# A change to a kernel

A Trainium2 kernel in raw Bass. Each change is traced through the code before it is run; then its result is given, and at the end why.

## The inputs

The reference program's inputs, by name, type and shape:

~~~text
L0_attn_hidden_states: float32 [4, 256, 256]
L0_attn_position_ids: int32 [4, 256]
L0_attn_q_w: float32 [256, 256]
L0_attn_k_w: float32 [256, 256]
L0_attn_v_w: float32 [256, 256]
L0_attn_o_w: float32 [256, 256]
L0_attn_W1: float32 [32, 8, 8]
L0_attn_b1: float32 [32, 1, 8]
L0_attn_ttt_norm_weight: float32 [32, 8]
L0_attn_ttt_norm_bias: float32 [32, 8]
L0_attn_ttt_lr_weight: float32 [32, 1, 256]
L0_attn_ttt_lr_bias: float32 [32, 1]
L0_attn_learnable_token_idx: float32 [16]
L0_attn_post_norm_weight: float32 [256]
L0_attn_post_norm_bias: float32 [256]
L0_ffn_router_gate: float32 [8, 256]
L0_ffn_expert_gate_up: float32 [8, 256, 256]
L0_ffn_expert_down: float32 [8, 128, 256]
~~~

## The kernel

This version passes the check below. Parts that the changes do not touch are left out, as marked.

~~~python
import concourse.bass as bass
from concourse import mybir
from contextlib import ExitStack
F32 = mybir.dt.float32
U32 = mybir.dt.uint32
ALU = mybir.AluOpType
ACT = mybir.ActivationFunctionType
AX = mybir.AxisListType
P = 128
B, L, HS = 4, 256, 256
NH, HD, K = 32, 8, 16
NG = 8
GT = L // NG
KC = HS // P
HH = P // HD
C1 = HD + 1
NE, NI = 8, 128
NF = 2 * B
NS = NF * NE // 2
SLOTS = [0, 3, 5, 5, 5, 5, 5, 4]
SMALL_WIDTHS = dict(ident=P, gam_row=HS, w0=C1 * HD, gam=HD, bet=HD, lrb=1, lti=K, inv=K, bet_row=HS, iota=NE, bmask=4,
                    cmask=4, mask_tok=GT, mask_last=GT, post_w=KC, post_b=KC, sel=P)
# ... lines 23 to 27 left out
EPS, EPS_IN = 1e-6, 1e-5
F32R = mybir.dt.float32r
TOP = 0xFFFFF000
BR = P + 1
# ... lines 32 to 37 stand in the diff
        def sem(name):
            return ctx.enter_context(nc.semaphore(name))
        bank = [ctx.enter_context(nc.psum_tensor(f"bank{i}", [P, 512], F32)) for i in range(8)]
        x_bt = sb("x_bt", [P, NG, HS])
        small = sb("small", [P, SMALL_N])
        wkv = sb("wkv", [P, 2, KC, HS])
        wq = sb("wq", [P, KC, HS])
        wo = sb("wo", [P, KC, HS])
        wlrt = sb("wlrt", [P, KC, RT])
        gup_hi = sb("gup_hi", [P, KC, NE, 2 * NI])
        gup_lo = sb("gup_lo", [P, KC, NE, 2 * NI])
        down = sb("down", [P, NE, HS])
# ... lines 50 to 53 left out
        ident, bmask, cmask, mask_tok, mask_last, iota, inv, lti = (
            part(k) for k in ("ident", "bmask", "cmask", "mask_tok", "mask_last", "iota", "inv", "lti"))
        sel = small[0:4, SMALL["sel"][0]:SMALL["sel"][0] + P]
        gam_row, bet_row = part("gam_row"), part("bet_row")
        gam, bet, w0, lrb = part("gam"), part("bet"), part("w0"), part("lrb")
        post_w, post_b = part("post_w"), part("post_b")
        xn = sb("xn", [P, NG, HS])
# ... lines 61 to 67 stand in the diff
        stats = sb("stats", [P, NG, 6])
        mv = sb("mv", [P, NG, 2])
        std_in = sb("std_in", [P, NG])
        rstd_in = sb("rstd_in", [P, NG])
        nmean = sb("nmean", [P, 3])
        wt = sb("wt", [P, KC, HS])
# ... lines 74 to 76 left out
        tok = sb("tok", [P, K])
        ntok = sb("ntok", [P, 1])
        mask = sb("mask", [P, GT])
        mask2 = sb("mask2", [P, GT])
        g2 = sb("g2", [P, HD])
        xkT = sb("xkT", [P, KC, NG, P])
        xqT = sb("xqT", [P, KC, B, L])
        xqm = sb("xqm", [P, 2, KC, B, 4, GT])
        KP = sb("KP", [P, 2, C1, GT])
# ... lines 86 to 96 stand in the diff
        sxx = sb("sxx", [P, K])
        sv = sb("sv", [P, 2, K])
        cs = sb("cs", [P, 2, K])
        hb = sb("hb", [P, 2, K * HD])
        W = bank[3][:, P:P + HD * C1]
        x_ps = bank[3][:, 0:P]
        sgb = bank[3][:, 200:200 + HD * GT].rearrange("p (d t) -> p d t", d=HD)
        rr = bank[3][:, 456:456 + 2 * K].rearrange("p (r t) -> p r t", t=K)
        sgT = sb("sgT", [P, HS])
        sgpad = sb("sgpad", [P, 2, NH, B, HD])
        dW = sb("dW", [P, C1 * HD])
        A = sb("A", [P, 2, 4, KC * B * GT])
        wblk = sb("wblk", [P, 2, B * KC, P])
        mx = sb("mx", [P, NF, 8])
        mi = sb("mi", [P, NF, 8], U32)
        mif = bank[3][:, 488:488 + 2 * NF].rearrange("p (f k) -> p f k", k=2)
        gap = sb("gap", [P, NF])
# ... lines 114 to 123 stand in the diff
        xqb = sb("xqb", [P, 2, B, HS])
        zc = x_bt[:, :, :].rearrange("p (u b) c -> p u (b c)", u=2)
        yn = xn[:, :, :].rearrange("p (u b) c -> p u b c", u=2)
        biasr = xn[0:4, :, :].rearrange("p (u b) c -> p u (b c)", u=2)
        x_tok = xkT[:, :, :, :].rearrange("p k j t -> p (k j t)").rearrange("p (f c) -> p f c", c=HS)
# ... lines 129 to 136 stand in the diff
        osd = sb("osd", [P, B])
        ors = sb("ors", [P, B])
        yT = xqm[:, :, :, :, :, :].rearrange("p u k j b t -> p u k j b t")
        def flat(a):
# ... lines 141 to 154 stand in the diff
        block = ctx.enter_context(nc.Block())
        def f_bank(f):
            return (2, 6, 4, 5, 3, 7, 0, 1)[f]
        def y_rows(f, k):
# ... lines 159 to 162 left out
        def _(sp):
            sp.dma_start(x_bt[0:P // 2, 0, :], x_bt_d[0:P // 2, 0, :]).then_inc(S_["x_0"], 16)
            sp.dma_start(small[:, 0:EARLY_N], small_d[:, 0:EARLY_N]).then_inc(S_["small"], 16)
            sp.dma_start(x_bt[:, 1:4, :], x_bt_d[:, 1:4, :]).then_inc(S_["x_a"], 16)
            sp.dma_start(x_bt[:, 4:8, :], x_bt_d[:, 4:8, :]).then_inc(S_["x_b"], 16)
            sp.dma_start(wq[:, :, :], wq_d).then_inc(S_["wq"], 16)
            for k in range(KC):
                sp.dma_start(gup[k], gup_d[:, k]).then_inc(S_[f"gup{k}"], 16)
            sp.wait_ge(S_["zero_w"], 1)
            sp.dma_start(bass.AP(wblk_d, 0, [[P, P], [BR * P, B * KC], [1, P]]), wblk[:, 0, :, :]).then_inc(S_["zero_d"], 16)
            sp.dma_start(down[:, :, :], down_d).then_inc(S_["down"], 16)
            sp.dma_start(wo[:, :, :], wo_d).then_inc(S_["wo"], 16)
            sp.wait_ge(S_["zero_d"], 16)
            def save_w(j):
                sp.wait_ge(S_["wrow"], j + 1)
                if j:
                    sp.wait_ge(S_["w_loaded"], 16 * j)
                sp.dma_start(bass.AP(wblk_d, 0, [[HD * P + HD, P], [P, HD], [1, HD]]),
                             wrow[:, 0:HD * HD].rearrange("p (c d) -> p c d", d=HD)).then_inc(S_["w_saved"], 16)
            def load_w(j):
                sp.wait_ge(S_["w_saved"], 16 * (j + 1))
                if j >= 2:
                    sp.wait_ge(S_["z0"], j - 1)
                sp.dma_start(wblk[:, j % 2, :, :],
                             bass.AP(wblk_d, 0, [[P, P], [BR * P, B * KC], [1, P]])).then_inc(S_["w_loaded"], 16)
            def save_b(j):
                if j:
                    sp.wait_ge(S_["b_saved"], 64 * j)
                else:
                    sp.wait_ge(S_["xnT"], 5)
# ... lines 193 to 198 stand in the diff
            for j in range(NG):
                if j + 1 < NG:
                    save_w(j + 1)
                if j + 1 < NG:
# ... lines 203 to 208 stand in the diff
            for f in range(0, NF, 2):
                sp.wait_ge(S_["fin"], f + 2)
                sp.dma_start(out_d[:, f:f + 2, :], G[:, f:f + 2, :]).then_inc(S_["out"], 16)
            sp.wait_ge(S_["out"], 16 * NF // 2)
        @block.gpsimd
        def _(pool):
            mask_bc = mask[:, :].unsqueeze(1).broadcast_to([P, KC * B, GT])
            def mask_scores(j, i):
                pool.wait_ge(S_["scored"], 4 * j + i)
                scores = A[:, j % 2, i - 1, :].rearrange("p (h t) -> p h t", t=GT)
                pool.tensor_tensor(scores, scores, mask_bc, ALU.mult).then_inc(S_["masked"], 1)
# ... lines 220 to 239 left out
            def normalise_input(first, end, count):
                pool.wait_ge(S_["rin"], count)
                for j in range(first, end):
                    pool.tensor_scalar(xn[:, j, :], x_bt[:, j, :], mv[:, j, 0:1], rstd_in[:, j:j + 1],
                                       ALU.subtract, ALU.mult).then_inc(S_["xn"], 1)
            def bias_targets(j):
                pool.wait_ge(S_["pair_done"] if j else S_["pair0T"], j or 1)
# ... lines 247 to 249 left out
                pool.tensor_tensor(q, q, gb[:, :].unsqueeze(1).broadcast_to([P, GT, HD]), ALU.add).then_inc(S_["targets"], 1)
            def masked_queries(j):
                pool.wait_ge(S_["qchc"], 2 + 2 * (j // 4))
                if j >= 2:
                    pool.wait_ge(S_["sc"], 4 * (j - 1))
                for h in range(4):
# ... lines 256 to 266 stand in the diff
                    if u:
                        pool.wait_ge(S_["yn"], 2 * (k + 1))
                    pool.tensor_tensor(zg[:, k, :].rearrange("p (b c) -> p b c", c=HS),
                                       zc[:, u, 512 * k:512 * k + 512].rearrange("p (b c) -> p b c", c=HS),
                                       gam_row.unsqueeze(1).broadcast_to([P, 2, HS]), ALU.mult).then_inc(S_["zg"], 1)
            def pad_grads(j):
                pool.wait_ge(S_["sgT"], j + 1)
                if j >= 2:
                    pool.wait_ge(S_["z"], 2 * (j - 1))
                for hf in range(KC):
                    heads = slice(HH * hf, HH * hf + HH)
                    pool.tensor_tensor(sgpad[:, j % 2, heads, :, :],
# ... lines 279 to 281 left out
                                       ALU.mult).then_inc(S_["sgp"], 1)
            def residual(f):
                if f < 2:
                    pool.wait_ge(S_["osum"], f + 1)
                else:
                    pool.wait_ge(S_["yn"], 2 * B)
                pool.wait_ge(S_["res"], f + 1)
                pool.tensor_tensor(G[:, f, :], G[:, f, :], x_tok[:, f, :], ALU.add).then_inc(S_["fin"], 1)
# ... lines 290 to 293 left out
            def lower_tiles(first, end):
                pool.wait_ge(S_["hi"], 3)
                pool.tensor_tensor(xn_lo[:, :, first:end, :].bitcast(F32R), xnT[:, :, first:end, :], xn_hi[:, :, first:end, :],
                                   ALU.subtract).then_inc(S_["split"], 1)
# ... lines 298 to 304 left out
            def routes():
                pool.wait_ge(S_["rmax"], 1)
                pool.tensor_tensor(gap[:, :], mx[:, :, 0], mx[:, :, 1], ALU.subtract).then_inc(S_["gap"], 1)
            def route_weights():
                pool.wait_ge(S_["onehot"], 2)
                pool.wait_ge(S_["s12"], 2)
                for k in range(2):
                    link(pool.tensor_tensor(oh[:, k, :, :], oh[:, k, :, :],
                                            s12[:, k, :].unsqueeze(2).broadcast_to([P, NF, NE]), ALU.mult))
                pool.tensor_tensor(wexp[:, :, :], oh[:, 0, :, :], oh[:, 1, :, :], ALU.add).then_inc(S_["wx"], 1)
            bias_targets(0)
            normalise_input(4, 8, 3)
            bias_targets(1)
            pool.wait_ge(S_["small2"], 16)
# ... lines 319 to 329 stand in the diff
                mask_scores(0, i)
            def query_bias(n):
                pool.wait_ge(S_["rowsc"], 4)
                for i in range(n, n + 2):
                    rows = xqb[:, i // B, i % B, :]
                    pool.tensor_tensor(rows, rows, bet_row, ALU.add).then_inc(S_["xqb"], 1)
            def first_half_rows():
                for k in range(2):
                    pool.wait_ge(S_["zr"], k + 1)
                    pool.wait_ge(S_["zg"], k + 1)
                    rows = o[:, k, :].rearrange("p (a d) -> p a d", d=HD)
                    link(pool.tensor_tensor(rows, rows, zr[:, k, :].unsqueeze(2).broadcast_to([P, 64, HD]), ALU.mult))
                    pool.wait_ge(S_["xqb"], 2 * B)
# ... lines 343 to 382 left out
        def _(act):
            act.dma_start(x_bt[P // 2:P, 0, :], x_bt_d[P // 2:P, 0, :]).then_inc(S_["x_0"], 16)
# ... lines 385 to 393 left out
            def normalise_early():
                act.wait_ge(S_["nmean"], 1)
                for j in range(1, 4):
                    act.activation(xn[:, j, :], x_bt[:, j, :], ACT.Identity, bias=nmean[:, j - 1:j]).then_inc(S_["xc"], 1)
                act.wait_ge(S_["rin"], 2)
                for j in range(1, 4):
                    act.wait_ge(S_["xc"], j)
                    act.activation(xn[:, j, :], xn[:, j, :], ACT.Copy, scale=rstd_in[:, j:j + 1]).then_inc(S_["xna"], 1)
            def xn_out0():
                act.wait_ge(S_["xnT"], 1)
                act.copy(xnT[:, :, 0, :], bank[4][:, 0:KC * P].rearrange("p (k t) -> p k t", k=KC)).then_inc(S_["xnTc"], 1)
            def xn_out(banks, count, first, end):
                for k in range(KC):
                    act.wait_ge(S_["xnT"], count + k)
                    act.copy(xnT[:, k, first:end, :].rearrange("p j t -> p (j t)"),
                             bank[banks[k]][:, 0:P * (end - first)]).then_inc(S_["xnTc"], 1)
            def keys_out(n, banks, first, end):
                for hf in range(KC):
                    act.wait_ge(S_["kch"], 2 * n + hf + 1)
                    act.copy(xkT[:, hf, first:end, :].rearrange("p j t -> p (j t)"),
                             bank[banks[hf]][:, P * (first % 4):P * (first % 4) + P * (end - first)]).then_inc(S_["kchc"], 1)
            def queries_out(u):
                for hf in range(KC):
                    act.wait_ge(S_["qch"], 2 * u + hf + 1)
                    act.copy(xqT[:, hf, :, P * u:P * u + P].rearrange("p b (j t) -> p j b t", t=GT),
                             bank[hf][:, :].rearrange("p (j b t) -> p j b t", j=4, b=B)).then_inc(S_["qchc"], 1)
            def rates(n, first, end):
# ... lines 421 to 423 left out
                act.activation(sig[:, GT * first:GT * end], eta[:, GT * first:GT * end], ACT.Sigmoid,
                               bias=lrb).then_inc(S_["sig"], 1)
            def query_rows(u):
                for i in range(2 * u, 2 * u + 2):
                    act.wait_ge(S_["rows"], i + 1)
                    act.copy(xqb[:, u, :, P * (i % 2):P * (i % 2) + P],
                             bank[4 + 2 * (i % 2)][:, :].rearrange("p (b c) -> p b c", b=B)).then_inc(S_["rowsc"], 1)
            def high_half(n):
                act.wait_ge(S_["top"], n + 1)
                act.copy(splits[n][1].bitcast(F32R), tops[n]).then_inc(S_["hi"], 1)
            def scores_out(j, i):
                act.wait_ge(S_["sc"], 4 * j + i)
                act.activation(A[:, j % 2, i - 1, :], bank[2][:, 0:256], ACT.Identity,
                               bias=one[:, 0:1]).then_inc(S_["scored"], 1)
            def step_std(n):
                act.wait_ge(S_["vrc"], n + 1)
# ... lines 440 to 463 stand in the diff
                if u:
                    act.wait_ge(S_["zv"], 2)
                views = (zsq.rearrange("p w (k h d) -> p (w k) h d", k=2, d=HD),
                         x_bt[:, 4 * u:4 * u + 4, :].rearrange("p b (h d) -> p b h d", d=HD))
                for view, func in zip(views, (ACT.Square, ACT.Copy)):
                    for k in range(2):
                        if func == ACT.Square:
                            act.wait_ge(S_["z"], 8 * u + 6 + k + 1)
                        act.activation(view[:, :, HH * k:HH * k + HH, :].rearrange("p b h d -> p h b d"),
                                       bank[k][:, :].rearrange("p (h b d) -> p h b d", b=B, d=HD), func
                                       ).then_inc(S_["zc"], 1)
            def norm_z(u):
                for k in range(2):
                    act.wait_ge(S_["zv"], 2 * u + k + 1)
                    act.activation(zs[:, k, :], zv[:, k, :], ACT.Sqrt, bias=eps[:, 0:1], scale=1.0 / HD).then_inc(S_["zs"], 1)
# ... lines 479 to 483 left out
            def post_rows(f):
                act.wait_ge(S_["yTp"], f + 1)
                for k in range(KC):
                    act.activation(yT[:, f // B, k, :, f % B, :],
                                   y_rows(f, k).rearrange("p (j t) -> p j t", t=GT), ACT.Identity,
                                   scale=post_w[:, k:k + 1], bias=post_b[:, k:k + 1]).then_inc(S_["yTa"], 1)
# ... lines 490 to 492 left out
            preload_sqrt(0)
            input_std(1, 1, 4)
            normalise_early()
            step_std(0)
            input_std(2, 4, 8)
            xn_out((2, 4), 2, 1, 4)
            keys_out(0, (0, 1), 0, 4)
            step_std(1)
            xn_out((2, 4), 4, 4, 8)
            high_half(0)
# ... lines 503 to 525 stand in the diff
                slot += SLOTS[j]
                expert_slot(slots.pop(0))
                if j == 1:
                    scores_out(1, 1)
                    expert_slot(slots.pop(0))
                    scores_out(1, 2)
                else:
                    preload_sqrt(2 * j)
                    scores_out(j, 1)
                    step_std(2 * j)
# ... lines 536 to 542 left out
                    expert_slot(slots.pop(0))
                scores_out(j, 3)
                expert_slot(slots.pop(0))
                if j != 4:
                    scores_out(j, 4)
                if j > 1:
                    preload_sqrt(2 * j + 1)
                    step_std(2 * j + 1)
                if j == 4:
                    scores_out(j, 4)
                for i in slots:
                    expert_slot(i)
# ... lines 555 to 563 stand in the diff
            post_rows(5)
        @block.vector
        def _(v):
# ... lines 567 to 574 left out
            def input_stats(sem_name, first, end):
                v.wait_ge(S_[sem_name], 16 if first else 32)
# ... lines 577 to 582 left out
            def input_rstd(n, first, end):
                v.wait_ge(S_["std"], n + 1)
                v.reciprocal(rstd_in[:, first:end], std_in[:, first:end]).then_inc(S_["rin"], 1)
# ... lines 586 to 588 left out
            v.tensor_scalar(xn[:, 0, :], x_bt[:, 0, :], mv[:, 0, 0:1], rstd_in[:, 0:1],
                            ALU.subtract, ALU.mult).then_inc(S_["xn0"], 1)
# ... lines 591 to 594 left out
            v.tensor_tensor(W.rearrange("p (d c) -> p c d", c=C1), w0.rearrange("p (c d) -> p c d", d=HD),
                            wmean[:, :].unsqueeze(2).broadcast_to([P, C1, HD]), ALU.add).then_inc(S_["w"], 1)
            v.tensor_tensor(wrow[:, :].rearrange("p (c d) -> p c d", d=HD), w0.rearrange("p (c d) -> p c d", d=HD),
                            wmean[:, :].unsqueeze(2).broadcast_to([P, C1, HD]), ALU.add).then_inc(S_["wrow"], 1)
# ... lines 599 to 603 left out
            v.scalar_tensor_tensor(out=wt_heads, in0=wsum[:, :].unsqueeze(2).broadcast_to([P, KC * NH, HD]), scalar=-1.0 / HD,
                                   in1=wt_heads, op0=ALU.mult, op1=ALU.add).then_inc(S_["wt"], 1)
            def token_rates():
                link(v.tensor_tensor(tok[:, :], inv, lti, ALU.add))
                link(v.tensor_scalar(tok[:, :], tok[:, :], 0.0, None, ALU.max))
                v.tensor_scalar(ntok[:, :], tok[:, K - 1:K], -1.0 / HD, None, ALU.mult).then_inc(S_["tok"], 1)
                v.wait_ge(S_["tok"], 1)
            rows_out = bank[7][:, 0:NG * RT].rearrange("p (j e) -> p j e", e=RT)
            def rates_to_pairs(n, first, end):
                v.wait_ge(S_["eta"], n + 1)
                v.transpose(eta[:, GT * first:GT * end].rearrange("p (j t) -> p j t", t=GT),
                            rows_out[:, first:end, 0:NH]).then_inc(S_["etaT"], 1)
# ... lines 616 to 621 left out
            def group_to_pairs(ring, bk):
                keys_by_channel(ring, bk[:, 0:256])
                return targets_by_token(ring, bk[:, 256:512])
            def route_choices():
                v.wait_ge(S_["eta"], 2)
                logits = rows_out[:, :, NH:RT]
                for f in range(NF):
                    ins = v.max(mx[:, f, :], logits[:, f, :])
                ins.then_inc(S_["rmax"], 1)
                v.wait_ge(S_["rmax"], 1)
                for f in range(NF):
                    ins = v.max_index(mi[:, f, :], mx[:, f, :], logits[:, f, :])
                ins.then_inc(S_["rmax"], 1)
                v.wait_ge(S_["rmax"], 2)
                v.tensor_copy(mif, mi[:, :, 0:2]).then_inc(S_["rmax"], 1)
                v.wait_ge(S_["small2"], 16)
                v.wait_ge(S_["rmax"], 3)
                for k in range(2):
                    v.tensor_tensor(oh[:, k, :, :], iota.unsqueeze(1).broadcast_to([P, NF, NE]),
                                    mif[:, :, k:k + 1].broadcast_to([P, NF, NE]), ALU.is_equal).then_inc(S_["onehot"], 1)
            OPS = 17
            def minibatch(j, ring, m, fill, last=False):
# ... lines 644 to 659 left out
                v.tensor_tensor(pr1[:, :].rearrange("p (t d c) -> p t d c", d=HD, t=K),
                                kt.unsqueeze(2).broadcast_to([P, K, HD, C1]),
                                W.rearrange("p (d c) -> p d c", c=C1).unsqueeze(1).broadcast_to([P, K, HD, C1]),
                                ALU.mult).then_inc(chain, 1)
                if m == 0 and (not isinstance(j, int) or j):
                    v.wait_ge(S_["w_saved"], 16 * j)
                    v.wait_ge(S_["b_saved"], 64 * j)
                    v.tensor_copy(wrow[:, :].rearrange("p (c d) -> p d c", d=HD),
                                  W.rearrange("p (d c) -> p d c", c=C1)).then_inc(S_["wrow"], 1)
# ... lines 669 to 676 left out
                v.tensor_tensor(u, x, g2[:, :].unsqueeze(1).broadcast_to([P, K, HD]), ALU.mult).then_inc(chain, 1)
                v.tensor_tensor(pq, x, q, ALU.mult).then_inc(chain, 1)
                done(3)
                v.tensor_tensor(xx, x, xs, ALU.mult).then_inc(chain, 1)
                done(4)
                v.tensor_tensor(ux, x, u, ALU.mult).then_inc(chain, 1)
# ... lines 683 to 692 left out
                v.tensor_tensor(rs[:, :, :], rr, S[:, 1:3, :], ALU.mult).then_inc(chain, 1)
                v.tensor_tensor(rr, rr, sg_n.unsqueeze(1).broadcast_to([P, 2, K]), ALU.mult).then_inc(chain, 1)
# ... lines 695 to 697 left out
                v.tensor_tensor(aq, q, b3(rr[:, 0, :]), ALU.mult).then_inc(chain, 1)
                done(12)
                v.scalar_tensor_tensor(out=cs[:, :, :], in0=S[:, 0:2, :], scalar=-1.0 / HD,
                                       in1=rr[:, 1:2, :].broadcast_to([P, 2, K]),
                                       op0=ALU.mult, op1=ALU.mult).then_inc(chain, 1)
                v.tensor_tensor(sg_td, u, b3(rr[:, 1, :]), ALU.mult).then_inc(chain, 1)
                done(14)
                v.tensor_tensor(x, x, b3(cs[:, 1, :]), ALU.mult).then_inc(chain, 1)
# ... lines 706 to 715 left out
                v.tensor_tensor(pr2[:, :].rearrange("p (d c t) -> p d c t", c=C1, d=HD),
                                kp.unsqueeze(1).broadcast_to([P, HD, C1, K]),
                                sg.unsqueeze(2).broadcast_to([P, HD, C1, K]), ALU.mult).then_inc(S_["sg"], 1)
# ... lines 719 to 723 left out
                v.scalar_tensor_tensor(out=W, in0=dW[:, :], scalar=ntok[:, 0:1], in1=W,
                                       op0=ALU.mult, op1=ALU.add).then_inc(S_["w"], 1)
            def upper_half(n):
# ... lines 727 to 734 left out
                v.tensor_scalar(tops[n].bitcast(U32), full.bitcast(U32), TOP, None, ALU.bitwise_and).then_inc(S_["top"], 1)
            def group(j, ring, fills=lambda m, i: None, last=False):
                def next_pairs(i):
# ... lines 738 to 744 stand in the diff
                gradients_out(j)
            def gradients_out(j):
                if not isinstance(j, int) or j:
                    v.wait_ge(S_["sgp"], 2 * j)
                v.transpose(sgT[:, :].rearrange("p (h d) -> p d h", d=HD),
                            sgb[:, :, :].rearrange("p d t -> p (d t)")).then_inc(S_["sgT"], 1)
            def half_variance(u):
                for k in range(2):
                    v.wait_ge(S_["zc"], 4 * u + 2)
                    v.tensor_reduce(zv[:, k, :], zsq[:, k, :].rearrange("p (a d) -> p a d", d=HD), AX.X,
                                    ALU.add).then_inc(S_["zv"], 1)
            def first_half_factors():
                for k in range(2):
                    v.wait_ge(S_["zs"], k + 1)
                    v.reciprocal(zr[:, k, :], zs[:, k, :]).then_inc(S_["zr"], 1)
# ... lines 760 to 770 left out
            def second_half_rows(k):
                p0 = post_count
                v.wait_ge(S_["zs"], 3 + k)
# ... lines 774 to 782 left out
            def post_rows(f):
                v.wait_ge(S_["yTp"], f + 1 if f >= 4 else f // 2 * 2 + 2)
                for k in range(KC):
                    v.tensor_scalar(yT[:, f // B, k, :, f % B, :],
                                    y_rows(f, k).rearrange("p (j t) -> p j t", t=GT),
                                    post_w[:, k:k + 1], post_b[:, k:k + 1], ALU.mult, ALU.add).then_inc(S_["yTv"], 1)
            def half_normalise(u, k):
                v.wait_ge(S_["os"], 2 * u + k + 1)
                link(v.reciprocal(ors[:, 2 * k:2 * k + 2], osd[:, 2 * k:2 * k + 2]), S_["post0"], post_count)
                for b in range(2):
                    i = 2 * k + b
                    v.tensor_scalar(yn[:, u, i, :], o[:, k, HS * b:HS * b + HS], omv[:, i, 0:1], ors[:, i:i + 1],
                                    ALU.subtract, ALU.mult).then_inc(S_["yn"], 1)
# ... lines 796 to 802 stand in the diff
                if i == 0:
                    input_stats("x_a", 1, 4)
                    v.wait_ge(S_["var"], 2)
                    v.tensor_scalar(nmean[:, :], mv[:, 1:4, 0], -1.0, None, ALU.mult).then_inc(S_["nmean"], 1)
# ... lines 807 to 810 left out
                elif i == 1:
                    token_rates()
                    input_stats("x_b", 4, 8)
                    v.wait_ge(S_["sig"], 1)
                elif i == 3:
                    input_rstd(2, 4, 8)
            def second_fills(i):
                if i == 0:
                    v.wait_ge(S_["pair"], 1)
                    group_to_pairs(1, bank[6]).then_inc(S_["pair_done"], 1)
                elif i == 1:
# ... lines 822 to 824 left out
                elif i == 2:
                    rates_to_pairs(1, 1, NG)
# ... lines 827 to 829 left out
            rates_to_pairs(0, 0, 1)
            v.wait_ge(S_["keys0"], 1)
            minibatch(0, 0, 0, first_fills)
# ... lines 833 to 840 stand in the diff
                group(i + 2, 0)
                group(i + 3, 1)
            def first_half_a(m, i):
# ... lines 844 to 871 left out
        def _(pe):
# ... lines 873 to 889 left out
            def rates(first, end):
# ... lines 891 to 894 left out
                ins.then_inc(S_["eta"], 1)
            def pair_rows(j, bk):
                for hf in range(KC):
                    pe.transpose(bk[:, P * hf:P * hf + P], xkT[:, hf, j, :], ident)
                return target_rows(j, bk[:, 256:512])
            def target_rows(j, rows):
                for k in range(KC):
                    ins = pe.matmul(rows, xnT[:, k, j, :], wt[:, k, :], start=(k == 0), stop=(k == KC - 1))
                return ins
            def key_rows(j, rows):
# ... lines 905 to 930 stand in the diff
                    pe.wait_ge(S_["rowsc"], 2)
                else:
                    pe.wait_ge(S_["xnTc"], 5)
                    pe.wait_ge(S_["pair_done"], 1)
                for hf in range(KC):
# ... lines 936 to 977 stand in the diff
                if j == 0:
                    pe.wait_ge(S_["qchc"], 4)
                if j == 4:
                    pe.wait_ge(S_["zc"], 4)
                rows_j = slice(32 * (j % 4), 32 * (j % 4) + 32)
                for hf in range(KC):
                    for b in range(B):
                        ins = pe.matmul(bank[hf][rows_j, :].rearrange("p (h b d) -> p h b d", b=B, d=HD)[:, :, b, :],
                                        xqT[:, hf, b, GT * j:GT * j + GT], wblk[:, j % 2, KC * b + hf, :],
                                        start=(b == 0), stop=False, skip_group_check=True)
                ins.then_inc(S_["z0"], 1)
            def group_end(j):
                pe.wait_ge(S_["masked"], 4 * (j + 1))
                rows_j = slice(32 * (j % 4), 32 * (j % 4) + 32)
                for h in range(NH):
                    hf, r = divmod(h, HH)
                    q, c = r // 4, GT * (4 * hf + r % 4)
                    if r == 0:
                        pe.wait_ge(S_["sgp"], 2 * j + hf + 1)
# ... lines 997 to 1001 left out
            def half_bias(u):
                pe.wait_ge(S_["small2"], 16)
                pe.wait_ge(S_["b_saved"], 256 * (u + 1))
                for k in range(2):
                    pe.matmul(bank[k][:, :], sel, biasr[:, u, 512 * k:512 * k + 512],
                              start=False, stop=False, skip_group_check=True)
            def post_channels(f):
                pe.wait_ge(S_["yn"], f + 1)
                if f == 0:
                    pe.wait_ge(S_["scored"], 4 * NG)
                if f == 2:
                    pe.wait_ge(S_["yTv"], 4)
# ... lines 1014 to 1020 stand in the diff
            def project(f):
                if f < B:
                    pe.wait_ge(S_["yTv"], 8)
# ... lines 1024 to 1026 left out
                for k in range(KC):
                    ins = pe.matmul(bank[f_bank(f)][:, 256:512], yT[:, f // B, k, f % B].rearrange("p b t -> p (b t)"), wo[:, k, :],
# ... lines 1029 to 1045 left out
            target_rows(1, bank[6][:, 256:512]).then_inc(S_["pair"], 1)
# ... lines 1047 to 1049 left out
            pair_rows(2, bank[5]).then_inc(S_["pair"], 1)
            pe.wait_ge(S_["wq"], 16)
            channels(wq, (0, 1), 0, "qch")
            pe.wait_ge(S_["xnTc"], 5)
            pe.wait_ge(S_["etaT"], 1)
            rates(1, NG)
            query_rows(0)
# ... lines 1057 to 1067 stand in the diff
                slot += SLOTS[j]
                expert_slot(slots.pop(0))
                tile(j, 1)
# ... lines 1071 to 1076 stand in the diff
                tile(j, 3)
# ... lines 1078 to 1085 stand in the diff
                for i in slots:
                    expert_slot(i)
                if j % 4 == 3:
                    half_bias(j // 4)
            group_end(NG - 1)
            post_channels(2)
            post_channels(3)
# ... lines 1093 to 1100 stand in the diff
                for _ in range(count):
                    pe.matmul(bank[1][:, 0:256], pe_warm[:, 0:P], pe_warm[:, :], start=True, stop=True)
            pe.wait_ge(S_["zc"], 8)
            pe.wait_ge(S_["ov"], 3)
# ... lines 1105 to 1107 left out
            for f in range(4, NF):
                post_channels(f)
            for f in range(4, NF):
                project(f)
def kernel(**inputs):
# ... lines 1113 to 1123 left out
    gu = a["L0_ffn_expert_gate_up"].reshape(NE, KC, P, NI, 2).transpose(2, 1, 0, 4, 3).reshape(P, KC, NE, 2 * NI)
# ... lines 1125 to 1154 left out
~~~

## The check

Each version is built for the chip and then run in the instruction-level simulator with its race detector on. The run must end, and the outputs must be finite and agree with the reference within bounds. A version can fail by a data race, a semaphore race, a deadlock, NaN or inf, wrong values, a read of memory that it has not written, or a refusal by the build. The simulator fills memory that was never written with NaN and refuses most reads of bytes that still belong to an earlier tile. The race detector takes semaphore waits and drains, with what follows from them, as order. Queue order serves between TensorE's matmuls and transposes, except in the row-tile case below; on another engine it does not order a compute instruction's write after an earlier compute instruction's read, whatever the distance. It also counts as data races, when nothing orders them, two engines on one PSUM bank and 32-partition quadrant, reads included; two matmuls from different row tiles of one tiling mode into one bank and quadrant; and two Pool instructions in which different Q7 cores both read or both write the same 16 partitions, the cores being counted from each operand's start partition. A wait on an engine's compute instruction covers its earlier compute instructions. Most reads of SBUF or PSUM bytes last written under another tensor's name are refused, padding included.

## Change 1, to the kernel above

~~~diff
--- before.py
+++ after.py
@@ -32,6 +32,7 @@
 RT = NH + NE
 def build(nc, x_bt_d, small_d, wkv_d, wq_d, wlrt_d, gup_d, down_d, wo_d, out_d):
     wblk_d = nc.dram_tensor("w_blocks", [B * KC * BR, P], F32, kind="Internal")
+    share_d = nc.dram_tensor("shares", [NF * NE, P], F32, kind="Internal")
     with ExitStack() as ctx:
         def sb(name, shape, dt=F32):
             return ctx.enter_context(nc.sbuf_tensor(name, shape, dt))
@@ -61,7 +62,8 @@
         xnT = sb("xnT", [P, KC, NG, P])
         xn_hi = sb("xn_hi", [P, KC, NG, P])
         xn_lo = sb("xn_lo", [P, KC, NG, P])
-        xn_top = sb("xn_top", [P, KC * NG * P])
+        share = sb("share", [P, 2, NE, 2 * P])
+        xn_top = share[:, 1, :, :].rearrange("p e t -> p (e t)")
         eps_in = sb("eps_in", [P, 1])
         eps = sb("eps", [P, 1])
         one = sb("one", [P, 1])
@@ -86,11 +88,11 @@
         KT = sb("KT", [P, 2, GT, C1])
         QP = sb("QP", [P, 2, GT, HD])
         eta = sb("eta", [P, NG * GT])
-        sig = sb("sig", [P, NG * GT])
+        sig = eta
         wrow = sb("wrow", [P, C1 * HD])
         wmean = sb("wmean", [P, C1])
         pr1 = sb("pr1", [P, HD * K * C1])
-        pr2 = sb("pr2", [P, C1 * HD * K])
+        pr2 = pr1
         T = sb("T", [P, 5, HD * K])
         S = sb("S", [P, 3, K])
         rs = sb("rs", [P, 2, K])
@@ -114,10 +116,11 @@
         s12 = sb("s12", [P, 2, NF])
         oh = sb("oh", [P, 2, NF, NE])
         wexp = sb("wexp", [P, NF, NE])
-        gate = sb("gate", [P, 2, 2, NI])
-        upw = sb("upw", [P, 2, 2, NI])
-        hh = sb("hh", [P, 2, 2, NI])
-        hT = sb("hT", [P, 2, 2, P])
+        shareT = sb("shareT", [NF * NE, P])
+        gate = sb("gate", [P, 2, 2 * P])
+        up = sb("up", [P, 2, 2 * P])
+        gw = sb("gw", [P, 2 * P])
+        hT = sb("hT", [P, 2, 2 * P])
         G = sb("G", [P, NF, HS])
         pe_warm = sb("pe_warm", [P, 256])
         warm = sb("warm", [P, 2 * NG + 2])
@@ -129,8 +132,7 @@
         zsq = wkv[:, :, :, :].rearrange("p w k c -> p w (k c)")
         zg = sb("zg", [P, 2, 512])
         zv = sb("zv", [P, 2, 64])
-        zs = sb("zs", [P, 2, 64])
-        zr = sb("zr", [P, 2, 64])
+        zs = zr = zv
         o = zg
         ostat = sb("ostat", [P, B, 6])
         omv = sb("omv", [P, B, 2])
@@ -141,14 +143,14 @@
             return a.rearrange("p a b c -> p (a b c)") if len(a.shape) == 4 else a.rearrange("p a b -> p (a b)")
         sgpad_flat = sgpad[:, :, :, :, :].rearrange("p r h b d -> p (r h b d)")
         gup = (sgpad_flat, flat(G[:, :, :]))
-        tops = (flat(x_bt[:, :, :]), flat(A[:, :, :, :]), xn_top[:, :])
+        tops = (flat(x_bt[:, :, :]), flat(A[:, :, :, :]), xn_top)
         splits = [(gup[0], flat(gup_hi[:, 0]), flat(gup_lo[:, 0])), (gup[1], flat(gup_hi[:, 1]), flat(gup_lo[:, 1])),
                   (flat(xnT[:, :, :, :]), flat(xn_hi[:, :, :, :]), flat(xn_lo[:, :, :, :]))]
         names = """keys0 warm x_0 x_a x_b small small2 wkv wq wlrt gup0 gup1 down wo xt
             dve0 pool0 var std rin nmean xc xna xn0 xn xnT xnTc kch kchc qch qchc eta etaT sig wt
             pair0k pair0 pair0T rows rowsc xqb rmax onehot gap s12 wx tok kts
             zero_w zero_d top hi split queries pair pair_done targets sc scored mask masked chain vrc rstd sg w wrow w_saved w_loaded b_saved
-            sgT sgp z0 z zc gu gact h hTp hT y g
+            sgT sgp z0 z zc shareTp shareTc share_d share gu gact gw h y g
             zg zv zs zr orow post0 osum ov os yn yTp yTa yTv o res fin out"""
         S_ = {n: sem("s_" + n) for n in names.split()}
         ROWS = slice(0, P)
@@ -193,6 +195,13 @@
                 for b in range(B):
                     sp.dma_start(biasr[j % 4:j % 4 + 1, j // 4, :].rearrange("p (h b d) -> p b h d", b=B, d=HD)[:, b],
                                  wrow[b * NH:b * NH + NH, HD * HD:]).then_inc(S_["b_saved"], 16)
+            def load_shares(pair):
+                if pair >= 2:
+                    sp.wait_ge(S_["h"], 8 * (pair - 1))
+                for half in range(2):
+                    sp.dma_start(share[:, pair % 2, 4 * half:4 * half + 4, :],
+                                 bass.AP(share_d, (4 * half * NF + 2 * pair) * P, [[0, P], [NF * P, 4], [1, 2 * P]])
+                                 ).then_inc(S_["share"], 16)
             save_w(0)
             load_w(0)
             save_b(0)
@@ -203,6 +212,14 @@
                     load_w(j + 1)
                 if j + 1 < NG:
                     save_b(j + 1)
+                if j == 0:
+                    sp.wait_ge(S_["shareTc"], 1)
+                    sp.dma_start(bass.AP(share_d, 0, [[P, NF], [NF * P, NE], [1, P]]), shareT[:, :]).then_inc(S_["share_d"], 16)
+                    sp.wait_ge(S_["share_d"], 16)
+                    load_shares(0)
+                    load_shares(1)
+                if j in (2, 4):
+                    load_shares(1 + j // 2)
                 if j == 7:
                     sp.wait_ge(S_["sc"], 4 * NG)
                     sp.dma_start(x_tok[:, :, :], x_bt_d).then_inc(S_["xt"], 16)
@@ -256,11 +273,16 @@
                     pool.tensor_scalar(xqm[:, j % 2, :, :, h, :], xqT[:, :, :, GT * j:GT * j + GT],
                                        cmask[:, h:h + 1], 0.0, ALU.mult, ALU.add).then_inc(S_["queries"], 1)
             def hidden_product(i):
-                pool.wait_ge(S_["gact"], 3 * (i + 1))
+                pair, e = divmod(i, NE)
+                pool.wait_ge(S_["gact"], 2 * i + 1)
+                if i % 4 == 0:
+                    pool.wait_ge(S_["share"], 16 * (i // 4 + 1))
+                pool.tensor_tensor(gw[:, :], gate[:, i % 2, :], share[:, pair % 2, e, :], ALU.mult).then_inc(S_["gw"], 1)
+                pool.wait_ge(S_["gw"], i + 1)
+                pool.wait_ge(S_["gact"], 2 * i + 2)
                 if i >= 2:
-                    pool.wait_ge(S_["hTp"], i - 1)
-                pool.tensor_tensor(hh[:, i % 2, :, :], gate[:, i % 2, :, :], upw[:, i % 2, :, :],
-                                   ALU.mult).then_inc(S_["h"], 1)
+                    pool.wait_ge(S_["y"], i - 1)
+                pool.tensor_tensor(hT[:, i % 2, :], gw[:, :], up[:, i % 2, :], ALU.mult).then_inc(S_["h"], 1)
             def half_scale(u):
                 for k in range(2):
                     pool.wait_ge(S_["zc"], 4 * u + 4)
@@ -319,11 +341,11 @@
             score_masks()
             lower_half(0)
             lower_half(1)
+            routes()
+            lower_tiles(0, 2)
+            route_weights()
             masked_queries(0)
-            lower_tiles(0, 2)
-            routes()
             masked_queries(1)
-            route_weights()
             lower_tiles(2, NG)
             bias_targets(2)
             for i in range(1, 5):
@@ -440,24 +462,18 @@
                 act.activation(sv[:, 0, :], sxx[:, :], ACT.Sqrt, bias=eps[:, 0:1], scale=1.0 / HD).then_inc(S_["rstd"], 1)
                 act.activation(sv[:, 1, :], sxx[:, :], ACT.Identity, bias=eps[:, 0:1], scale=1.0 / HD).then_inc(S_["rstd"], 1)
             def expert_slot(i):
-                f, e = divmod(i, 4)
+                if i >= 10 and i % NE == 2:
+                    output_rows(i // NE - 1)
                 if i < NS:
-                    bk = bank[4 + i % 2][:, :].rearrange("p (e g i) -> p e g i", e=2, g=2)
+                    bk = bank[4 + i % 2]
                     act.wait_ge(S_["gu"], i + 1)
                     if i >= 2:
                         act.wait_ge(S_["h"], i - 1)
-                    act.activation(gate[:, i % 2, :, :], bk[:, :, 0, :], ACT.Silu).then_inc(S_["gact"], 1)
-                    for r in range(2):
-                        act.activation(upw[:, i % 2, r, :], bk[:, r, 1, :], ACT.Copy,
-                                       scale=wexp[:, f, 2 * e + r:2 * e + r + 1]).then_inc(S_["gact"], 1)
-                if 1 <= i <= NS:
-                    act.wait_ge(S_["hTp"], i)
-                    if i >= 3:
-                        act.wait_ge(S_["y"], i - 2)
-                    act.copy(hT[:, (i - 1) % 2, :, :].rearrange("p e t -> p (e t)"), bank[6][:, 0:2 * P]).then_inc(S_["hT"], 1)
-                if i >= 5 and e == 1:
-                    act.wait_ge(S_["y"], i - 1)
-                    act.activation(G[:, f - 1, :], bank[7][:, 0:HS], ACT.Silu).then_inc(S_["g"], 1)
+                    act.activation(gate[:, i % 2, :], bk[:, 0:2 * P], ACT.Silu).then_inc(S_["gact"], 1)
+                    act.activation(up[:, i % 2, :], bk[:, 2 * P:4 * P], ACT.Copy).then_inc(S_["gact"], 1)
+            def output_rows(pair):
+                act.wait_ge(S_["y"], NE * (pair + 1))
+                act.activation(G[:, 2 * pair:2 * pair + 2, :].rearrange("p f c -> p (f c)"), bank[7][:, :], ACT.Silu).then_inc(S_["g"], 1)
             def preload_sqrt(n):
                 act.activation(warm[:, n:n + 1], eps[:, :], ACT.Sqrt)
             def half_out(u):
@@ -503,23 +519,23 @@
             queries_out(0)
             high_half(1)
             rates(1, 1, NG)
-            preload_sqrt(1)
             high_half(2)
             query_rows(0)
             keys_out(1, (0, 1), 4, 8)
-            step_std(2)
             act.wait_ge(S_["gap"], 1)
             act.activation(s12[:, 0, :], gap[:, :], ACT.Sigmoid).then_inc(S_["s12"], 1)
             act.activation(s12[:, 1, :], gap[:, :], ACT.Sigmoid, scale=-1.0).then_inc(S_["s12"], 1)
+            preload_sqrt(1)
+            step_std(2)
             queries_out(1)
-            preload_sqrt(2)
+            act.wait_ge(S_["shareTp"], 1)
+            act.copy(shareT[:, :], bank[5][0:NF * NE, 0:P]).then_inc(S_["shareTc"], 1)
             act.wait_ge(S_["hi"], 2)
             scores_out(0, 1)
             query_rows(1)
             for i in range(2, 5):
                 scores_out(0, i)
             step_std(3)
-            act.wait_ge(S_["wx"], 1)
             slot = 0
             for j in range(1, NG):
                 slots = list(range(slot, slot + SLOTS[j]))
@@ -555,9 +571,8 @@
             act.wait_ge(S_["small2"], 16)
             preload_sqrt(0)
             half_out(1)
-            expert_slot(NS)
             norm_z(1)
-            expert_slot(NS + 1)
+            output_rows(3)
             preload_sqrt(0)
             norm_o(1)
             post_rows(4)
@@ -738,7 +753,7 @@
                     if i == 0 and not last:
                         v.wait_ge(S_["pair"], j + 1)
                         first = isinstance(j, int) and j == 1
-                        group_to_pairs(1 - ring, bank[5 if first else 2]).then_inc(S_["pair_done"], 1)
+                        group_to_pairs(1 - ring, bank[5 if first else 6]).then_inc(S_["pair_done"], 1)
                     fills(0, i)
                 minibatch(j, ring, 0, next_pairs)
                 minibatch(j, ring, 1, lambda i: fills(1, i), last)
@@ -796,7 +811,7 @@
             def gate_rows(first, end):
                 for f in range(first, end):
                     v.wait_ge(S_["o"], f + 1)
-                    v.wait_ge(S_["g"], f + 1)
+                    v.wait_ge(S_["g"], f // 2 + 1)
                     v.tensor_tensor(G[:, f, :], bank[f_bank(f)][:, 256:512], G[:, f, :], ALU.mult).then_inc(S_["res"], 1)
             post_count = [0]
             def first_fills(i):
@@ -833,8 +848,9 @@
             minibatch(0, 0, 1, second_fills)
             gradients_out(0)
             def routes_and_rates(m, i):
+                if (m, i) == (0, 0):
+                    route_choices()
                 if (m, i) == (0, 1):
-                    route_choices()
                     v.wait_ge(S_["sig"], 2)
             group(1, 1, routes_and_rates)
             with v.Fori(0, 4, 2) as i:
@@ -905,26 +921,23 @@
                 for k in range(KC):
                     ins = pe.matmul(rows, xnT[:, k, j, :], wk[:, k, :], start=(k == 0), stop=(k == KC - 1))
                 return ins
+            def next_pair_rows(j):
+                pe.wait_ge(S_["pair_done"], j - 1)
+                pair_rows(j, bank[6]).then_inc(S_["pair"], 1)
             def tile(j, i):
-                bk = bank[2]
-                if i == 1 and 1 < j < NG - 1:
-                    pe.wait_ge(S_["pair_done"], j + 1)
-                elif i == 1 and j == 0:
+                bk, q = bank[2], i - 1
+                if i == 1 and j == 0:
                     pe.wait_ge(S_["xnTc"], 5)
                 else:
-                    pe.wait_ge(S_["scored"], 4 * j + max(i - 1, 0))
-                if i == 0:
-                    pair_rows(j + 1, bk).then_inc(S_["pair"], 1)
-                else:
-                    q = i - 1
-                    pe.wait_ge(S_["queries"], 4 * (j + 1))
-                    for hf in range(KC):
-                        for b in range(B):
-                            ins = pe.matmul(bk[32 * b:32 * b + 32, P * hf:P * hf + P],
-                                            xkT[32 * q:32 * q + 32, hf, j, GT * b:GT * b + GT],
-                                            xqm[32 * q:32 * q + 32, j % 2, hf, b, :, :].rearrange("p h t -> p (h t)"),
-                                            start=True, stop=True)
-                    ins.then_inc(S_["sc"], 1)
+                    pe.wait_ge(S_["scored"], 4 * j + i - 1)
+                pe.wait_ge(S_["queries"], 4 * (j + 1))
+                for hf in range(KC):
+                    for b in range(B):
+                        ins = pe.matmul(bk[32 * b:32 * b + 32, P * hf:P * hf + P],
+                                        xkT[32 * q:32 * q + 32, hf, j, GT * b:GT * b + GT],
+                                        xqm[32 * q:32 * q + 32, j % 2, hf, b, :, :].rearrange("p h t -> p (h t)"),
+                                        start=True, stop=True)
+                ins.then_inc(S_["sc"], 1)
             def query_rows(u):
                 pe.wait_ge(S_["qchc"], 2 * (u + 1))
                 if u:
@@ -936,42 +949,40 @@
                     for b in range(B):
                         ins = pe.transpose(bank[4 + 2 * hf][:, P * b:P * b + P], xqT[:, hf, b, P * u:P * u + P], ident)
                     ins.then_inc(S_["rows"], 1)
+            def share_rows():
+                pe.wait_ge(S_["wx"], 1)
+                pe.wait_ge(S_["pair_done"], 2)
+                pe.transpose(bank[5][0:NF * NE, 0:P], wexp[:, :, :].rearrange("p f e -> p (f e)"), ident).then_inc(S_["shareTp"], 1)
             def expert_slot(i):
                 if i < NS:
-                    f, e = divmod(i, 4)
+                    pair, e = divmod(i, NE)
                     if i >= 2:
-                        pe.wait_ge(S_["gact"], 3 * (i - 1))
+                        pe.wait_ge(S_["gact"], 2 * (i - 1))
                     else:
                         pe.wait_ge(S_["rowsc"], 4)
-                        pe.wait_ge(S_["pair_done"], 2)
+                        pe.wait_ge(S_["shareTc"], 1)
                         pe.wait_ge(S_["split"], 3)
                         pe.wait_ge(S_["hi"], 3)
                     if i == 8:
                         pe.wait_ge(S_["split"], 4)
                     terms = [(x, w, k) for k in range(KC) for x, w in ((xn_hi, gup_hi), (xn_hi, gup_lo), (xn_lo, gup_hi))]
-                    for n, (x, w, k) in enumerate(terms):
-                        ins = pe.matmul(bank[4 + i % 2][:, :], x[:, k, f, :].bitcast(F32R),
-                                        w[:, k, 2 * e:2 * e + 2, :].rearrange("p e i -> p (e i)").bitcast(F32R),
-                                        start=(n == 0), stop=(n == len(terms) - 1))
+                    for g in range(2):
+                        for n, (x, w, k) in enumerate(terms):
+                            ins = pe.matmul(bank[4 + i % 2][:, 2 * P * g:2 * P * g + 2 * P],
+                                            w[:, k, e, NI * g:NI * g + NI].bitcast(F32R),
+                                            x[:, k, 2 * pair:2 * pair + 2, :].rearrange("p f t -> p (f t)").bitcast(F32R),
+                                            start=(n == 0), stop=(n == len(terms) - 1))
                     ins.then_inc(S_["gu"], 1)
-                if 1 <= i <= NS:
-                    pe.wait_ge(S_["h"], i)
-                    if i >= 2:
-                        pe.wait_ge(S_["hT"], i - 1)
+                if i >= 2:
+                    pair, e = divmod(i - 2, NE)
+                    pe.wait_ge(S_["h"], i - 1)
+                    if i == 2:
+                        pe.wait_ge(S_["down"], 16)
+                    if e == 0 and pair:
+                        pe.wait_ge(S_["g"], pair)
                     for r in range(2):
-                        ins = pe.transpose(bank[6][:, P * r:P * r + P], hh[:, (i - 1) % 2, r, :], ident)
-                    ins.then_inc(S_["hTp"], 1)
-                if i >= 2:
-                    f, e = divmod(i - 2, 4)
-                    pe.wait_ge(S_["hT"], i - 1)
-                    if i == 2:
-                        pe.wait_ge(S_["wx"], 1)
-                        pe.wait_ge(S_["down"], 16)
-                    if e == 0 and f:
-                        pe.wait_ge(S_["g"], f)
-                    for r in range(2):
-                        ins = pe.matmul(bank[7][:, 0:HS], hT[:, i % 2, r, :], down[:, 2 * e + r, :],
-                                        start=(e == 0 and r == 0), stop=(e == 3 and r == 1))
+                        ins = pe.matmul(bank[7][:, HS * r:HS * r + HS], hT[:, i % 2, P * r:P * r + P], down[:, e, :],
+                                        start=(e == 0), stop=(e == NE - 1))
                     ins.then_inc(S_["y"], 1)
             def group_start(j):
                 pe.wait_ge(S_["w_loaded"], 16 * (j + 1))
@@ -1014,7 +1025,7 @@
                 if f == 4:
                     pe.wait_ge(S_["sgT"], NG)
                 if f == 5:
-                    pe.wait_ge(S_["g"], NF)
+                    pe.wait_ge(S_["g"], NF // 2)
                 for k in range(KC):
                     ins = pe.transpose(y_rows(f, k), yn[:, f // 4, f % 4, P * k:P * k + P], ident)
                 ins.then_inc(S_["yTp"], 1)
@@ -1057,11 +1068,15 @@
             channels(wk, (0, 1), 1, "kch")
             pe.wait_ge(S_["kchc"], 4)
             channels(wq, (0, 1), 1, "qch")
+            share_rows()
             tile(0, 1)
             query_rows(1)
             group_start(0)
-            for i in range(2, 5):
-                tile(0, i)
+            tile(0, 2)
+            pe.wait_ge(S_["rowsc"], 4)
+            next_pair_rows(3)
+            tile(0, 3)
+            tile(0, 4)
             slot = 0
             for j in range(1, NG):
                 slots = list(range(slot, slot + SLOTS[j]))
@@ -1071,6 +1086,8 @@
                 if j == 1:
                     expert_slot(slots.pop(0))
                 group_end(j - 1)
+                if 2 <= j < NG - 2:
+                    next_pair_rows(j + 2)
                 tile(j, 2)
                 if j > 1:
                     expert_slot(slots.pop(0))
@@ -1078,8 +1095,6 @@
                 expert_slot(slots.pop(0))
                 tile(j, 4)
                 group_start(j)
-                if j + 2 < NG:
-                    tile(j + 1, 0)
                 if j == NG - 1:
                     post_channels(0)
                     post_channels(1)
@@ -1093,8 +1108,7 @@
             expert_slot(NS)
             expert_slot(NS + 1)
             pe.wait_ge(S_["wo"], 16)
-            pe.wait_ge(S_["gact"], 3 * NS)
-            pe.wait_ge(S_["hT"], NS)
+            pe.wait_ge(S_["gact"], 2 * NS)
             for f in range(4):
                 project(f)
             def zero_products(count):
~~~

### Trace

1. The hunks in the diff's order.
- DRAM: `share_d` [64,128] is added.
- SBUF: `share` [P,2,8,256] is added and `xn_top` becomes `share[:, 1]`. Aliases: `sig = eta`, `pr2 = pr1`, `zs = zr = zv`.
- `shareT`, `up` and single-buffered `gw` are added; `gate` and `hT` change shape; `hh` is gone.
- Semaphores `shareTp shareTc share_d share gw` replace `hTp hT`.
- SP gains `load_shares` and the store of `shareT`.
- Pool: new `hidden_product`; routes move ahead of `masked_queries(0)`.
- ACT: `expert_slot` makes two activations; `output_rows` writes two blocks of G from bank 7; `step_std(2)` moves behind `s12`; the copy into `shareT` is added.
- Vector: pairs come from bank 6, the `g` wait is `f // 2 + 1`, and `route_choices` moves to fill (0,0).
- PE: `next_pair_rows` (bank 6), `share_rows` (bank 5), transposed gate/up matmuls (banks 4 and 5), `y` in both halves of bank 7, and new end waits.

2. `share` and `xn_top`. One half is 8*256 = 2048 floats, equal to KC*NG*P. Does `load_shares(1)` overwrite tops while they are read? It follows `sp.wait_ge(S_["shareTc"], 1)`. That copy stands after `high_half(2)` on ACT, and a wait covers earlier ACT work. Closed by that wait.

3. Share layout. `shareT` row f*8+e goes to offset f*P + e*NF*P. The load starts at (4*half*8+2*pair)*P and takes four experts by 256 tokens, which are blocks 2*pair and 2*pair+1. The store's shapes are 8x8x128 against 64x128; `save_b` similarly pairs [1,32,8] with [32,8]. The `share_d` wait of 16 orders store and load.

4. The `share` semaphore. `load_shares(0)` and `load_shares(1)` issue four DMAs, each adding 16, with no wait between them. Pool slot 0 waits `16 * (i // 4 + 1)` = 16. The Trainium skill (DMA: Bandwidth & Descriptors) says that DMAs in flight on one semaphore can jointly fill such a count before the first has landed. Slot 0 needs the first DMA only, yet a mixture can open the wait. That is a real weakness, open to a semaphore-race report or to a data race on `share`. Whether the detector orders DMA increments of one issuing queue is not printed.

5. `shareT` chain. PE waits `wx` 1 and `pair_done` 2, then writes bank 5 partitions 0 to 63. The Vector read of `pair_rows(2, bank[5])` is behind `pair_done` 2. Slots 0 and 1 wait `shareTc` 1 before using banks 4 and 5. Could it hang? `wx` needs `s12`, then `gap`, then `rmax` from fill (0,0), whose `eta` 2 comes from PE's earlier `rates(1, NG)`. ACT now waits `gap` before `step_std(2)`. The place of fill 0 relative to the `rstd` wait is left out, so no deadlock is shown.

6. Bank 6. `next_pair_rows(3)` follows `rowsc` 4 and waits `pair_done` 2. Arguments 4, 5, 6, 7 at j = 2..5 wait `pair_done` 3, 4, 5, 6. Vector group j waits `pair` j+1, so group 6 takes pair 7. The counts agree.

7. `hidden_product` by hand. Slot 0 waits `gact` 1 and `share` 16, writes `gw` and raises sem `gw` to 1. It waits `gw` 1 and `gact` 2, reads `gw` into `hT[:, 0]`, and raises `h` to 1. Slot 1 waits `gact` 3, and then `pool.tensor_tensor(gw[:, :], gate[:, i % 2, :], ...)` overwrites all of `gw`. Is the slot 0 read known to be complete?

8. What `gact` 3 implies: ACT's `if i >= 2: act.wait_ge(S_["h"], i - 1)` does not apply in slot 1, and `gu` 2 comes from PE, whose slot 1 does not wait on `h` (its `h` wait starts at i = 2). Nothing printed carries `h` 1 to Pool before this write. The wait on sem `gw` covers the write of `gw`, not its later read.

9. A middle slot, i = 9. The preceding read is product 8, which raises `h` to 9. ACT slot 9 waited only `h` 8, PE slot 9 waited `h` 8, and the `y` wait of 8 stands after the `gw` write and implies `h` 8. Slot 31 needs `h` 31, but `gact` 63 carries only `h` 30. The gap of one product persists. Pool issue order does not close it, because the check says queue order off TensorE does not order a compute instruction's write after an earlier compute instruction's read. There is only one `gw` buffer, so this is a write-after-read data race.

10. Load reuse: `load_shares(2)` waits `h` 8 and `load_shares(3)` waits `h` 16, so products 0..7 and 8..15 are over. `hT` reuse waits `y` i-1, covering PE's read of slot i-2. Both close.

11. Bank 7. For e = 0, r = 0 and then r = 1 both have `start=(e == 0)`. The Trainium skill (PSUM) says first_mm clears the bits of the whole 2 KiB bank. The r = 1 start therefore clears the bits of columns 0:256, and e = 1, r = 0 overwrites expert 0's partial sum. Even token blocks lose expert 0: wrong values if the run reaches the comparison. A group check might also object, but its rule is not shown. The gate/up pair is different: each g runs all six terms before the next start, so nothing is lost.

12. `output_rows`: ACT slot 10 waits `y` 8, which PE issues in slot 9; PE slot 10 issues `gu` and then waits `g` 1. No cycle. Slots 18 and 26 repeat this, and the last call waits `y` 32 from PE slot 33.

13. Aliases. `pr2` is written after `done(14)`, which covers the early reduce of `pr1`; the next `pr1` write depends on W, and the lines around dW are left out. `sig = eta` is an in-place activation. `zs = zr = zv` runs in place through the `zv`, `zs`, `zr` waits; the second half's reuse rests partly on left-out lines.

14. Weighing. The overwrite of `gw` against the preceding product's read lacks an order on every schedule, first in slot 1. The shared DMA semaphore is met in slot 0, but its report depends on how queued DMA increments are treated, and it could also surface as a data race on `share`. The bank 7 clearing is certain too, but shows later. The forecast is a data race on Pool's `gw`, with a semaphore race as the nearest alternative.

Verdict before the run: it fails with a data race (chance of passing: 3 in 100).

### Result

The version failed with a semaphore race.

~~~text
SemaphoreRace: Pool (I-250) waits for semaphore $178 s_share >= 16, which can be met by SP (I-86) (incremented it to 16) and also by SP (I-89) (incremented it to 64): on hardware the wait may pass after either.
~~~

## Trying a fix

Step 4 found it: Pool I-250 is slot 0's `share` wait for 16; SP I-86 and I-89 fit the first and fourth load, reaching 16 and 64. Each load must await its predecessors. Separately, steps 9 and 11 leave `gw` and bank 7 faulty; both are mended.

~~~diff
--- before.py
+++ after.py
@@ -200,4 +200,6 @@
                     sp.wait_ge(S_["h"], 8 * (pair - 1))
                 for half in range(2):
+                    if pair or half:
+                        sp.wait_ge(S_["share"], 16 * (2 * pair + half))
                     sp.dma_start(share[:, pair % 2, 4 * half:4 * half + 4, :],
                                  bass.AP(share_d, (4 * half * NF + 2 * pair) * P, [[0, P], [NF * P, 4], [1, 2 * P]])
@@ -278,4 +280,6 @@
                 if i % 4 == 0:
                     pool.wait_ge(S_["share"], 16 * (i // 4 + 1))
+                if i:
+                    pool.wait_ge(S_["h"], i)
                 pool.tensor_tensor(gw[:, :], gate[:, i % 2, :], share[:, pair % 2, e, :], ALU.mult).then_inc(S_["gw"], 1)
                 pool.wait_ge(S_["gw"], i + 1)
@@ -983,5 +987,5 @@
                     for r in range(2):
                         ins = pe.matmul(bank[7][:, HS * r:HS * r + HS], hT[:, i % 2, P * r:P * r + P], down[:, e, :],
-                                        start=(e == 0), stop=(e == NE - 1))
+                                        start=(e == 0 and r == 0), stop=(e == NE - 1), skip_group_check=True)
                     ins.then_inc(S_["y"], 1)
             def group_start(j):
~~~

Each load is issued only after the earlier ones have counted, so 16, 32 and so on have one meaning. The `h` wait ends the read of `gw` before its overwrite. One start per pair clears bank 7, and the other half then overwrites on clear bits; the flag is the form `group_start` uses for a shared bank. The waits point backwards, so no cycle is expected. Left-out lines around the aliases `zr` and `pr2` remain the main risk. Chance of passing: 70 in 100.

The patched version passed the check.

The pass confirms the patch as a whole; it was not run on a chip. No run tested the `gw` or bank 7 hunk alone, so the need for each rests on the printed code and rules, not on a run. The `share` wait cures the race but gives up overlap: SP now waits for each load before issuing the next, holding back `save_w(2)` behind three of them. That each load must await its predecessors is therefore too strong: one semaphore per parity and half, with Pool's counts adapted, would keep the first four loads in flight together.

## Why change 1 failed

The deciding rule comes from the message: a wait must not be one that different increments in flight can meet. Among DMA increments on one semaphore, one that a wait did not count is safe only when it is ordered after that wait or after the increments that the wait counted. Against slot 0's wait, the second, third and fourth loads of `share` had neither order; the loads of pairs 2 and 3 come after it through their `h` waits. Before the change there were no `share` loads: the weights came from `wexp` on chip, as ACT's `scale` operand.

A run on a chip could go wrong. The Trainium skill (DMA: Bandwidth & Descriptors) says engines finish independently and that early completions of a later DMA can fill the count. Pool could read `share` before expert 0's rows have landed.

The trace in hindsight. Step 4 found the fault with the right DMAs and count, but left it as "open to a semaphore-race report or to a data race". Step 14 then ranked it below `gw`, its report depending on "how queued DMA increments are treated". The page cited in step 4 rules out order from the queue: completion is not FIFO per issuing engine. The wait on `share` 16 stands in slot 0, before the first write of `gw`, while the `gw` conflict needs slot 1. So the semaphore race was certain and stood first in Pool's order.

Steps 7 to 9 hold: no printed wait carries the preceding `h` to the next `gw` write. Step 11 also holds by the PSUM page. No run reported either fault, so their outcomes are not shown. The patched version has neither: it waits `h` i before writing `gw`, and starts bank 7 only at `e == 0 and r == 0`.

To carry over. When a change issues several DMAs on one semaphore with no wait between them, treat a wait that counts only some of them as a semaphore race, even if one queue issues them all, unless the others are ordered after that wait or after the increments that it counted. Rank it by where that wait stands against the other faults.
